# A change to a kernel

A Trainium2 kernel in raw Bass. Each change is traced through the code before it is run; then its result is given, and at the end why.

## The inputs

From the reference program:

~~~python
kernel_name = 'mk_perceiver_d4_seqx_r8_f6c637'
~~~

The reference program's inputs, by name, type and shape:

~~~text
x: float32 [16, 32, 256]
ctx_512: float32 [16, 512, 64]
L0_xattn_Wq: float32 [2048, 256]
L0_xattn_w_kc_q: float32 [16, 128, 192]
L0_xattn_w_kc_kv: float32 [16, 128, 64]
L0_xattn_W_qr: float32 [16, 192, 64]
L0_xattn_W_kr: float32 [16, 64, 64]
L0_xattn_Wo: float32 [256, 2048]
L0_attn_Wq: float32 [256, 256]
L0_attn_bq: float32 [256]
L0_attn_Wk: float32 [256, 256]
L0_attn_bk: float32 [256]
L0_attn_Wv: float32 [256, 256]
L0_attn_bv: float32 [256]
L0_attn_Wo: float32 [256, 256]
L0_attn_bo: float32 [256]
L0_ffn_gate_w: float32 [8, 256]
L0_ffn_w_gate: float32 [8, 256, 176]
L0_ffn_w_up: float32 [8, 256, 176]
L0_ffn_w_down: float32 [8, 176, 256]
L0_ffn_shgate_w: float32 [256]
L0_ffn_shw_gate: float32 [256, 352]
L0_ffn_shw_up: float32 [256, 352]
L0_ffn_shw_down: float32 [352, 256]
L1_xattn_Wq: float32 [256, 256]
L1_xattn_Wkv_expand: float32 [512, 64]
L1_xattn_Wout: float32 [256, 256]
L1_attn_wq: float32 [256, 2048]
L1_attn_bq: float32 [2048]
L1_attn_wk: float32 [256, 512]
L1_attn_bk: float32 [512]
L1_attn_wv: float32 [256, 512]
L1_attn_bv: float32 [512]
L1_attn_wo: float32 [2048, 256]
L1_attn_bo: float32 [256]
L1_ffn_wq_gate: int32 [704, 256]
L1_ffn_s_gate: float32 [704]
L1_ffn_wq_up: int32 [704, 256]
L1_ffn_s_up: float32 [704]
L1_ffn_wq_down: int32 [256, 704]
L1_ffn_s_down: float32 [256]
L2_xattn_Wq: float32 [2048, 256]
L2_xattn_w_kc_q: float32 [16, 128, 192]
L2_xattn_w_kc_kv: float32 [16, 128, 64]
L2_xattn_W_qr: float32 [16, 192, 64]
L2_xattn_W_kr: float32 [16, 64, 64]
L2_xattn_Wo: float32 [256, 2048]
L2_attn_Wq: float32 [256, 256]
L2_attn_Wk: float32 [256, 16]
L2_attn_Wv: float32 [256, 16]
L2_attn_Wo: float32 [256, 256]
L2_attn_bo: float32 [256]
L2_ffn_w1: float32 [704, 256]
L2_ffn_w2: float32 [256, 704]
L2_ffn_w3: float32 [704, 256]
L3_xattn_Wq: float32 [2048, 256]
L3_xattn_w_kc_q: float32 [16, 128, 192]
L3_xattn_w_kc_kv: float32 [16, 128, 64]
L3_xattn_W_qr: float32 [16, 192, 64]
L3_xattn_W_kr: float32 [16, 64, 64]
L3_xattn_Wo: float32 [256, 2048]
L3_attn_in_proj_w: float32 [1288, 256]
L3_attn_conv_w: float32 [768, 4]
L3_attn_conv_b: float32 [768]
L3_attn_dt_bias: float32 [8]
L3_attn_A_log: float32 [8]
L3_attn_D_skip: float32 [8]
L3_attn_norm_w: float32 [512]
L3_attn_out_proj_w: float32 [256, 512]
L3_ffn_w1: float32 [1024, 256]
L3_ffn_w2: float32 [1024, 256]
L3_ffn_w3: float32 [256, 1024]
~~~

## The kernel

This version passes the check below. Parts that the changes do not touch are left out, as marked.

~~~python
from contextlib import ExitStack
import numpy as np
import concourse.bass as bass
from concourse import mybir
F32 = mybir.dt.float32
F32R = mybir.dt.float32r
BF16 = mybir.dt.bfloat16
I32 = mybir.dt.int32
U32 = mybir.dt.uint32
ALU = mybir.AluOpType
ACT = mybir.ActivationFunctionType
AX = mybir.AxisListType
P = 128
BATCH, SEQ, D = 16, 32, 256
TOK = BATCH * SEQ
NT = TOK // P
KD = D // P
LCTX, DC = 512, 64
KT = LCTX // P
H = 16
DCQ, HQ = 192, 96
DH = 128
EPS = 1e-5
EPS_Q = 1e-5
ROUND = 12582912.0
TOP_BITS = -4096
# ... lines 27 to 33 left out
    def settle(self, engine):
        engine.wait_ge(self.sem, self.n)
# ... lines 36 to 38 left out
        def sb(name, width, parts=P, dtype=F32):
            return ctx.enter_context(nc.sbuf_tensor(name, [parts, width], dtype))
        self.x_res = sb("x_res", NT * D)[:, :].rearrange("p (t d) -> p t d", t=NT)
        self.xn = sb("xn", NT * D)[:, :].rearrange("p (t d) -> p t d", t=NT)
        self.xn_t = sb("xn_t", KD * TOK)[:, :].rearrange("p (k n) -> p k n", k=KD)
        self.ctx_keys = sb("ctx_keys", BATCH * LCTX, dtype=F32R)
        self.q_high = sb("q_high", 2 * TOK, dtype=F32R)
        self.q_low = sb("q_low", 2 * TOK, dtype=F32R)
# ... lines 47 to 51 left out
        self.work = sb("work", 7168)
        self.ident = sb("ident", P)
# ... lines 54 to 57 left out
        self.ones = sb("ones", P)
        self.small = sb("small", 256)
        self.bank = [ctx.enter_context(nc.psum_tensor(f"bank{i}", [P, 512], F32)) for i in range(8)]
# ... lines 61 to 82 left out
def cut(ap, at, *shape):
    n = int(np.prod(shape))
    v = ap[:, at:at + n]
    names = "abcde"[:len(shape)]
    if len(shape) == 1:
        return v
    return v.rearrange(f"p ({' '.join(names)}) -> p {' '.join(names)}", **dict(zip(names, shape)))
def start_stage(c):
    nc, d = c.nc, c.dram
    rows = cut(c.ctx_rows, 0, BATCH, KT, DC)
    parts = cut(c.layer_w, 0, BATCH, KT, 2, DC)
# ... lines 94 to 98 left out
    rotated, masked, parted, turned, copied, g_made, g_copied, a_made, a_copied, w_made, w_copied = (
# ... lines 100 to 102 left out
    with nc.Block() as block:
# ... lines 104 to 170 left out
        def _(dve):
            half = DC // 2
            c.arrived(dve, "table")
            for i in range(steps):
                if i < BATCH:
# ... lines 176 to 185 left out
                    if k == KT - 1:
# ... lines 187 to 189 left out
                        dve.tensor_scalar(parts[:, 4 * q:4 * q + 4, :, 0].bitcast(I32), src.bitcast(I32), TOP_BITS, None,
                                          ALU.bitwise_and).then_inc(masked, 1)
# ... lines 192 to 201 left out
        def _(pool):
            c.g(pool.memset(c.ones[:, :], 1.0))
            c.g(pool.memset(c.small[:, 0:4], -0.5))
            for q in range(4):
                pool.wait_ge(masked, q + 1)
                seqs = slice(4 * q, 4 * q + 4)
                pool.tensor_tensor(parts[:, seqs, :, 1], rows[:, seqs], parts[:, seqs, :, 0], ALU.subtract).then_inc(parted, 1)
        @block.scalar
        def _(act):
            for i in range(steps):
                h, n = i - 1, i - 6
                if 0 <= h < H:
# ... lines 214 to 216 left out
                    act.copy(a_sb[h % 2], c.bank[2 + h % 2][:, 0:DC]).then_inc(a_copied, 1)
                if 0 <= n < BATCH:
                    act.wait_ge(turned, n + 1)
                    act.copy(c.ctx_keys[:, n * LCTX:(n + 1) * LCTX], c.bank[6 + n % 2][:, :]).then_inc(copied, 1)
# ... lines 221 to 225 left out
def layer_norm(c):
    nc = c.nc
    eps_added, rstd_ready, normed, turned, copied = c.ln
# ... lines 229 to 235 left out
    with nc.Block() as block:
        @block.vector
        def _(dve):
# ... lines 239 to 246 left out
            dve.tensor_scalar(var, mean_var[:, :, 1], EPS, None, ALU.add).then_inc(eps_added, 1)
            dve.wait_ge(rstd_ready, i + 1)
            for t in range(NT):
                dve.tensor_scalar(c.xn[:, t], c.x_res[:, t], mean_var[:, t, 0:1], rstd[:, t:t + 1],
                                  ALU.subtract, ALU.mult).then_inc(normed, 1)
            dve.wait_ge(turned, 2 * i + 1)
            dve.tensor_copy(c.xn_t[:, 0], c.bank[0][:, :]).then_inc(copied, 1)
        @block.gpsimd
        def _(pool):
# ... lines 256 to 259 left out
            pool.tensor_tensor(rstd, var, c.small[:, 0:4], ALU.pow).then_inc(rstd_ready, 1)
        @block.scalar
        def _(act):
            act.wait_ge(turned, 2 * i + 2)
            act.copy(c.xn_t[:, 1], c.bank[1][:, :]).then_inc(copied, 1)
        @block.tensor
        def _(pe):
            for t in range(NT):
                pe.wait_ge(normed, NT * i + t + 1)
                for k in range(KD):
                    mm = pe.transpose(c.bank[k][:, t * P:(t + 1) * P], c.xn[:, t, k * P:(k + 1) * P], c.ident[:, :])
                    if t == NT - 1:
                        mm.then_inc(turned, 1)
# ... lines 273 to 303 left out
def output_products(c, layer):
# ... lines 305 to 307 left out
    bank = c.bank[0][:, D:2 * D]
# ... lines 309 to 316 left out
    def copy(act, pr):
        act.wait_ge(u_made, pr + 1)
        act.copy(u_all[:, pr], bank).then_inc(u_copied, 1)
    return product, copy, u_copied
def queries_absorbed(c, layer, prefetch):
# ... lines 322 to 327 left out
    with nc.Block() as block:
# ... lines 329 to 343 left out
        def copy_q(eng, copy, pr, odd):
            eng.wait_ge(q_made, pr + 1)
            src = c.bank[6 + pr % 2][DC * odd:DC * odd + DC, :].rearrange("p (b s) -> p b s", b=BATCH)
            for half in range(2):
                copy(q_all[DC * half:DC * half + DC, :, slot(2 * pr + odd)], src).then_inc(q_copied[odd], 1)
# ... lines 349 to 357 left out
def queries_rotated(c, layer, prefetch):
# ... lines 359 to 372 left out
    with nc.Block() as block:
# ... lines 374 to 420 left out
        def _(dve):
            for h in range(H):
# ... lines 423 to 432 left out
                dve.tensor_tensor(out[0], out[0], part[0], ALU.subtract).then_inc(rotated, 1)
                dve.tensor_tensor(out[1], out[1], part[1], ALU.add).then_inc(rotated, 1)
        @block.scalar
        def _(act):
            for i in range(H + 3):
                if i < H:
# ... lines 439 to 447 left out
                    act.copy(qh_sb[i % 2], c.bank[1 + i % 2][:, :]).then_inc(qh_copied, 1)
                h = i - 3
                if h >= 0:
                    act.wait_ge(q_made, h + 1)
                    act.copy(q_all[:, :, slot(h)], c.bank[7][:, :].rearrange("p (b s) -> p b s", b=BATCH)).then_inc(q_copied, 1)
                if i < H and i % 2:
                    u_copy(act, i // 2)
def context_attention(c, layer, prefetch):
    nc = c.nc
    L = f"L{layer}"
    q_all = cut(c.q_area, 0, BATCH, TOK)
    q_high, q_low = (q[:, :].rearrange("p (i n) -> p i n", i=2) for q in (c.q_high, c.q_low))
# ... lines 460 to 464 left out
    def masked(b):
        return cut(c.out_w, 512 * (b % 2), TOK)
    neg_max = cut(c.small, 64, 64)
    sums = cut(c.small, 128, 64)
    inv = cut(c.small, 192, 64)
    rows = cut(c.ctx_rows, 0, BATCH, KT, DC)
    units = 4 * BATCH
    scored, maxed, exped, turned, valued, inverted, normed, mixed_turned, mixed_copied, projected, added = (
        c.stage_sem(f"{L}_{n}") for n in ("scored", "maxed", "exped", "turned", "valued", "inverted",
                                    "normed", "mixed_turned", "mixed_copied", "projected", "added"))
    turned_copied = [c.stage_sem(f"{L}_turned_copied{i}") for i in range(2)]
    q_masked, q_lowed, q_highed = (c.stage_sem(f"{L}_{n}") for n in ("q_masked", "q_lowed", "q_highed"))
    with nc.Block() as block:
# ... lines 478 to 481 left out
        def _(pe):
            def score(n):
# ... lines 484 to 489 left out
                for part in (q_high, q_low):
                    mm = pe.matmul(c.bank[n % 3][:, :], part[:, b % 2, m * P:(m + 1) * P], c.ctx_keys[:, b * LCTX:(b + 1) * LCTX],
                                   start=part is q_high, stop=part is q_low)
                mm.then_inc(scored, 1)
            def turn(n):
                pe.wait_ge(exped, n + 1)
                if n >= 2:
                    pe.wait_ge(turned_copied[n % 2], n // 2)
                for k in range(KT):
                    mm = pe.transpose(c.bank[3 + n % 2][:, k * P:(k + 1) * P], probs[n % 3][:, k * P:(k + 1) * P], c.ident[:, :])
                mm.then_inc(turned, 1)
            def value(n):
                b, m = n // 4, n % 4
                pe.wait_ge(turned_copied[n % 2], n // 2 + 1)
                if m == 0 and b:
                    pe.wait_ge(normed, b)
                for k in range(KT):
                    mm = pe.matmul(c.bank[5][:, m * DC:(m + 1) * DC], probs_t[n % 2][:, k], rows[:, b, k],
                                   start=k == 0, stop=k == KT - 1)
                mm.then_inc(valued, 1)
            def turn_mixed(b):
                pe.wait_ge(normed, b + 1)
                if b:
                    pe.wait_ge(mixed_copied, b)
                for half in range(2):
                    mm = pe.transpose(c.bank[6][:, half * P:(half + 1) * P],
                                      mixed[b % 2][:, half].rearrange("p a d -> p (a d)"), c.ident[:, :])
                mm.then_inc(mixed_turned, 1)
            def project(t):
                pe.wait_ge(mixed_copied, 4 * (t + 1))
                if t:
                    pe.wait_ge(added, t)
# ... lines 522 to 538 stand in the diff
        def mask_and_low(dve, b):
            if b >= 2:
                dve.wait_ge(q_highed, b - 1)
                dve.wait_ge(scored, 4 * (b - 1))
            dve.tensor_scalar(masked(b).bitcast(I32), q_all[:, b].bitcast(I32), TOP_BITS, None, ALU.bitwise_and).then_inc(q_masked, 1)
            dve.wait_ge(q_masked, b + 1)
            dve.tensor_tensor(q_low[:, b % 2], q_all[:, b], masked(b), ALU.subtract).then_inc(q_lowed, 1)
        @block.vector
# ... lines 547 to 553 stand in the diff
                    dve.wait_ge(scored, n + 1)
                    dve.tensor_reduce(neg_max[:, n:n + 1], c.bank[n % 3][:, :], AX.X, ALU.max, negate=True).then_inc(maxed, 1)
                m = n - 2
                if 0 <= m < units and m % 2 == 0:
                    dve.wait_ge(turned, m + 1)
                    if m >= 2:
                        dve.wait_ge(valued, m - 1)
                    dve.tensor_copy(probs_t[0].rearrange("p k n -> p (k n)"), c.bank[3][:, :]).then_inc(turned_copied[0], 1)
                if n % 4 == 3 and n >= 7:
                    b = n // 4 - 1
                    if b < BATCH:
                        dve.wait_ge(exped, 4 * b + 4)
                        dve.reciprocal(inv[:, 4 * b:4 * b + 4], sums[:, 4 * b:4 * b + 4]).then_inc(inverted, 1)
                        dve.wait_ge(inverted, b + 1)
                        dve.wait_ge(valued, 4 * b + 4)
                        if b >= 2:
                            dve.wait_ge(mixed_turned, b - 1)
# ... lines 571 to 578 stand in the diff
                act.wait_ge(scored, 4 * (b - 1))
            act.copy(q_high[:, b % 2], masked(b)).then_inc(q_highed, 1)
        @block.scalar
# ... lines 582 to 588 stand in the diff
                if 0 <= m < units and m % 2:
                    act.wait_ge(turned, m + 1)
                    if m >= 3:
                        act.wait_ge(valued, m - 1)
                    act.copy(probs_t[1].rearrange("p k n -> p (k n)"), c.bank[4][:, :]).then_inc(turned_copied[1], 1)
                if n < units:
                    act.wait_ge(maxed, n + 1)
                    if n >= 3:
                        act.wait_ge(turned, n - 2)
                    act.activation(probs[n % 3], c.bank[n % 3][:, :], ACT.Exp, bias=neg_max[:, n:n + 1],
                                   accum_out=sums[:, n:n + 1]).then_inc(exped, 1)
                if n >= 9 and n % 4 == 2:
# ... lines 601 to 605 left out
                    act.copy(mixed_t[t % 2][:, :, SEQ * (b % 4):SEQ * (b % 4) + SEQ],
# ... lines 607 to 611 left out
def narrow_attention(c, L, w_q, w_kv, w_o, kind, prefetch, group, bias_qkv=None, bias_o=None, context_t=None):
# ... lines 613 to 616 left out
    q_t = cut(c.work, 3072, KD, TOK)
    k_t = cut(c.work, 4096, KD, TOK)
    k_spread = cut(c.q_area, 0, 8, TOK)
# ... lines 620 to 622 left out
    o_t = cut(c.work, 4096, KD, TOK)
    maxes, sums, inv = (cut(c.small, 64 + 64 * i, NT, H) for i in range(3))
    scale = 0.25
    half_rot = {"whole": 8, "part": 4, "none": 0}[kind]
    names = ("projected", "q_rowed", "kv_rowed", "halved", "turned", "turned_copied", "spread", "spread_act", "scored", "shifted",
             "exped", "summed", "weighted", "p_turned", "valued", "gathered", "o_turned", "o_copied", "made", "added", "k_rotated", "q_rotated")
    s = {n: c.stage_sem(f"{L}_{n}") for n in names}
    one_head_kv = kind == "part"
    with nc.Block() as block:
# ... lines 632 to 635 left out
        def _(pe):
            c.arrived(pe, group)
            for t in range(NT):
# ... lines 639 to 641 left out
                tok = slice(t * P, (t + 1) * P)
                bq, bk = c.bank[t % 2], c.bank[2 + t % 2]
                last = bias_qkv is None
                for k in range(KD):
                    pe.matmul(bq[:, 0:D], c.xn_t[:, k, tok], w_q[:, k], start=k == 0, stop=last and k == 1)
                if bias_qkv is not None:
                    pe.matmul(bq[:, 0:D], c.ones[0:1, :], bias_qkv[:, 0:D], start=False, stop=True)
                if context_t is not None:
                    mm = pe.matmul(bk[:, :], context_t[:, tok], w_kv, start=True, stop=True)
                else:
                    n = w_kv.shape[2]
                    for k in range(KD):
                        mm = pe.matmul(bk[:, 0:n], c.xn_t[:, k, tok], w_kv[:, k], start=k == 0, stop=last and k == 1)
# ... lines 655 to 657 left out
            for src, sem, at in ((q_rows, "q_rotated", 4), (k_rows, "k_rotated", 6)):
# ... lines 659 to 663 left out
                for k in range(KD):
                    for t in range(NT):
                        mm = pe.transpose(c.bank[at + k][:, t * P:(t + 1) * P], src[:, t, k * P:(k + 1) * P], c.ident[:, :])
                    mm.then_inc(s["turned"], 1)
            for half in range(2):
                pe.wait_ge(s["spread"], 4 * (half + 1))
                pe.wait_ge(s["spread_act"], 4 * (half + 1))
                if half == 0:
                    pe.wait_ge(s["turned_copied"], 4)
# ... lines 673 to 704 left out
        def rotate(eng, count, x, at, done):
# ... lines 706 to 714 left out
            eng.tensor_tensor(lo, part[0], part[1], ALU.subtract).then_inc(done, 1)
            eng.tensor_tensor(hi, part[2], part[3], ALU.add).then_inc(done, 1)
        @block.vector
        def _(dve):
# ... lines 719 to 732 left out
            for i in (0, 2):
                dve.wait_ge(s["turned"], i + 1)
                dst, bank = ((q_t[:, 0], 4), None, (k_t[:, 0], 6))[i]
                dve.tensor_copy(dst, c.bank[bank][:, :]).then_inc(s["turned_copied"], 1)
            dve.wait_ge(s["turned_copied"], 4)
            for half in range(2):
                if half:
                    dve.wait_ge(s["scored"], 4)
                for h in range(0, 8, 2):
                    dve.tensor_scalar(k_spread[:, h], k_t[:, half], c.head_mask[:, h:h + 1], None, ALU.mult).then_inc(s["spread"], 1)
            for t in range(NT):
# ... lines 744 to 752 left out
                dve.tensor_tensor(dst, src, maxes[:, t].unsqueeze(2).to_broadcast([P, H, SEQ]), ALU.subtract).then_inc(s["shifted"], 1)
# ... lines 754 to 774 left out
        def _(act):
            for t in range(NT):
                act.wait_ge(s["projected"], t + 1)
                act.copy(q_rows[:, t], c.bank[t % 2][:, 0:D]).then_inc(s["q_rowed"], 1)
            for i in (1, 3):
                act.wait_ge(s["turned"], i + 1)
                dst, bank = (None, (q_t[:, 1], 5), None, (k_t[:, 1], 7))[i]
                act.copy(dst, c.bank[bank][:, :]).then_inc(s["turned_copied"], 1)
            act.wait_ge(s["turned_copied"], 4)
            for half in range(2):
                if half:
                    act.wait_ge(s["scored"], 4)
                for h in range(1, 8, 2):
                    act.activation(k_spread[:, h], k_t[:, half], ACT.Copy, scale=c.head_mask[:, h:h + 1]).then_inc(s["spread_act"], 1)
            for t in range(NT):
                act.wait_ge(s["shifted"], t + 1)
                act.activation(probs[:, t], probs[:, t], ACT.Exp, scale=scale).then_inc(s["exped"], 1)
            act.wait_ge(s["scored"], 8)
            for t in range(NT):
                for j in range(4):
                    act.wait_ge(s["valued"], 4 * t + j + 1)
                    lo = SEQ * j
                    act.copy(o_rows[lo:lo + SEQ, t], c.bank[4 * ((t + 1) % 2) + j][lo:lo + SEQ, 0:D]).then_inc(s["gathered"], 1)
            act.wait_ge(s["o_turned"], 2)
            act.copy(o_t[:, 1], c.bank[1][:, :]).then_inc(s["o_copied"], 1)
def grouped_attention(c, prefetch):
    nc = c.nc
    G, L = 4, "L1a"
# ... lines 803 to 812 left out
    maxes, sums, inv = (cut(c.small, 64 + 64 * i, BATCH) for i in range(3))
    bias_q_scaled = c.small[:, 240:256]
    scale = DH ** -0.5
# ... lines 816 to 818 left out
    with nc.Block() as block:
# ... lines 820 to 823 left out
        def _(pe):
            c.arrived(pe, "L1_attn")
            for t in range(NT):
# ... lines 827 to 830 left out
                pe.matmul(c.bank[t % 2][:, :], c.ones[0:1, :], bias_v, start=False, stop=True).then_inc(s["v_made"], 1)
            pe.wait_ge(s["v_copied"], NT)
            for kv in range(G):
                if kv:
                    pe.wait_ge(s["added"], NT * kv)
# ... lines 836 to 856 left out
                mm.then_inc(s["turned"], 1)
                pe.wait_ge(s["turned_copied"], kv + 1)
# ... lines 859 to 867 left out
                for t in range(NT):
                    if t >= 2:
                        pe.wait_ge(s["added"], NT * kv + t - 1)
# ... lines 871 to 878 left out
        def _(dve):
            c.arrived(dve, "L1_attn")
            dve.tensor_scalar(bias_q_scaled, bias_q, scale, None, ALU.mult).then_inc(s["bias_scaled"], 1)
# ... lines 882 to 884 left out
            for kv in range(G):
# ... lines 886 to 888 left out
                dve.tensor_scalar(k_t, c.bank[0][:, :], bias_k[:, kv:kv + 1], None, ALU.add).then_inc(s["k_copied"], 1)
                dve.wait_ge(s["scored"], kv + 1)
                if kv:
                    dve.wait_ge(s["turned"], kv)
# ... lines 893 to 895 left out
                dve.tensor_tensor(probs, src, maxes.unsqueeze(2).to_broadcast([P, BATCH, SEQ]), ALU.subtract).then_inc(s["shifted"], 1)
# ... lines 897 to 902 left out
                dve.wait_ge(s["turned"], kv + 1)
                if kv:
                    dve.wait_ge(s["valued"], 4 * kv)
                dve.tensor_copy(probs_t.rearrange("p t n -> p (t n)"), c.bank[0][:, :]).then_inc(s["turned_copied"], 1)
                for t in range(NT):
                    dve.wait_ge(s["made"], NT * kv + t + 1)
                    if kv:
                        dve.wait_ge(s["added"], NT * (kv - 1) + t + 1)
                    dve.tensor_tensor(c.x_res[:, t], c.x_res[:, t], c.bank[1 + t % 2][:, 0:D], ALU.add).then_inc(s["added"], 1)
        @block.scalar
        def _(act):
            act.wait_ge(s["bias_scaled"], 1)
            for kv in range(G):
                for g in range(G):
# ... lines 917 to 920 left out
                    act.activation(q_t[:, :, g], c.bank[1 + h % 2][:, :].rearrange("p (b s) -> p b s", b=BATCH), ACT.Identity,
                                   bias=bias_q_scaled[:, h:h + 1], scale=scale).then_inc(s["q_copied"], 1)
# ... lines 923 to 930 left out
HE = 176
HC = HE // 2
def gated_experts(c, L, experts, w_gate_up, w_down, weight_of, prepare):
    nc = c.nc
    silu = [cut(c.work, 256 * i, HE) for i in range(2)]
# ... lines 936 to 939 left out
    units = NT * experts
    with nc.Block() as block:
# ... lines 942 to 948 left out
        def _(pe):
            prepare["tensor"](pe)
            def up(n):
                t, e = divmod(n, experts)
                if n >= 3:
                    pe.wait_ge(s["gated"], n - 2)
                for k in range(KD):
                    mm = pe.matmul(c.bank[n % 3][:, 0:2 * HE], c.xn_t[:, k, t * P:(t + 1) * P], w_gate_up(e, k),
                                   start=k == 0, stop=k == 1)
                mm.then_inc(s["made"], 1)
            def turn(n):
                pe.wait_ge(s["gated"], n + 1)
                if n >= 2:
                    pe.wait_ge(s["turned_copied"], n - 1)
                for half in range(2):
                    mm = pe.transpose(c.bank[3 + n % 2][0:HC, half * P:(half + 1) * P], hidden[n % 2][:, half], c.ident[:, :])
                mm.then_inc(s["turned"], 1)
            def down(n):
                t, e = divmod(n, experts)
                pe.wait_ge(s["turned_copied"], n + 1)
                if e == 0 and t >= 2:
                    pe.wait_ge(s["added"], t - 1)
                for half in range(2):
                    mm = pe.matmul(c.bank[5 + t % 2][:, 0:D], hidden_t[n % 2][:, half], w_down(e, half),
                                   start=e == 0 and half == 0, stop=e == experts - 1 and half == 1)
                mm.then_inc(s["downed"], 1)
# ... lines 975 to 982 left out
        def _(dve):
            prepare["vector"](dve)
            for n in range(units + 3):
                if n < units:
                    t, e = divmod(n, experts)
                    dve.wait_ge(s["silued"], n + 1)
                    if n >= 2:
                        dve.wait_ge(s["turned"], n - 1)
                    up = c.bank[n % 3][:, HE:2 * HE]
                    out = hidden[n % 2].rearrange("p a b -> p (a b)")
                    weight = weight_of(t, e)
                    if weight is None:
                        dve.tensor_tensor(out, silu[n % 2], up, ALU.mult).then_inc(s["gated"], 1)
                    else:
                        dve.scalar_tensor_tensor(out, silu[n % 2], weight, up, ALU.mult, ALU.mult).then_inc(s["gated"], 1)
                if n >= 3 and (n - 3) % experts == experts - 1:
                    t = (n - 3) // experts
                    dve.wait_ge(s["downed"], (t + 1) * experts)
                    dve.tensor_tensor(c.x_res[:, t], c.x_res[:, t], c.bank[5 + t % 2][:, 0:D], ALU.add).then_inc(s["added"], 1)
        @block.scalar
        def _(act):
            prepare["scalar"](act)
            for n in range(units + 2):
                if n < units:
                    act.wait_ge(s["made"], n + 1)
                    if n >= 2:
                        act.wait_ge(s["gated"], n - 1)
                    act.activation(silu[n % 2], c.bank[n % 3][:, 0:HE], ACT.Silu).then_inc(s["silued"], 1)
                m = n - 2
                if m >= 0:
                    act.wait_ge(s["turned"], m + 1)
                    if m >= 2:
                        act.wait_ge(s["downed"], m - 1)
                    act.copy(hidden_t[m % 2].rearrange("p a b -> p (a b)"), c.bank[3 + m % 2][0:HC, 0:2 * P]).then_inc(s["turned_copied"], 1)
def nothing(engine):
    pass
def mixture(c, prefetch):
    w_gu = cut(c.layer_w, 2048, KD, 10, 2, HE)
    w_dn = cut(c.out_w, 0, 10, 2, D)[0:HC]
# ... lines 1022 to 1043 left out
    def vector(dve):
# ... lines 1045 to 1050 left out
        dve.tensor_tensor(logits[:, :, 0:8], all_logits[:, :, 0:8], col[:, 0].unsqueeze(2).to_broadcast([P, NT, 8]),
                          ALU.subtract).then_inc(logits_ready, 1)
        dve.tensor_scalar(logits[:, :, 8], all_logits[:, :, 8], -1.0, None, ALU.mult).then_inc(logits_ready, 1)
        dve.wait_ge(exped, 1)
        v(dve.tensor_reduce(col[:, 1], logits[:, :, 0:8], AX.X, ALU.add))
        v(dve.tensor_scalar(col[:, 2], logits[:, :, 8], 1.0, None, ALU.add))
# ... lines 1057 to 1069 left out
        v(dve.tensor_tensor(col[:, 5], chosen[:, :, 0], chosen[:, :, 1], ALU.add))
# ... lines 1071 to 1080 left out
        v(dve.tensor_tensor(weights[:, :, 0:8], weights[:, :, 0:8], second, ALU.add))
# ... lines 1082 to 1085 left out
    gated_experts(c, "L0f", 10, lambda e, k: w_gu[:, k, e], lambda e, half: w_dn[:, e, half],
                  lambda t, e: weights[:, t, e:e + 1],
                  {"sync": sync, "gpsimd": nothing, "tensor": tensor, "vector": vector, "scalar": scalar})
def scaled_integers(c, prefetch):
    w_gu, w_dn = cut(c.q_area, 4096, KD, 2, 4 * HE), cut(c.layer_w, 6144, 8, D)[0:HC]
# ... lines 1091 to 1097 left out
    def vector(dve):
        c.arrived(dve, "L1_ffn")
        c.arrived(dve, "L1_scales")
        for k in range(KD):
            w = w_gu[:, k].rearrange("p a b -> p (a b)")
            dve.scalar_tensor_tensor(w, w.bitcast(I32), 128.0, s_gu, ALU.subtract, ALU.mult).then_inc(ready, 1)
        dve.scalar_tensor_tensor(w_dn, w_dn.bitcast(I32), 128.0, s_dn.unsqueeze(1).to_broadcast([HC, 8, D]),
                                 ALU.subtract, ALU.mult).then_inc(ready, 1)
    gated_experts(c, "L1f", 4, lambda e, k: w_gu[:, k, :, e * HE:(e + 1) * HE],
                  lambda e, half: w_dn[:, 2 * e + half], lambda t, e: None,
                  {"sync": sync, "gpsimd": nothing, "tensor": lambda pe: pe.wait_ge(ready, 3), "vector": vector, "scalar": nothing})
def quantised_ffn(c, layer, prefetch):
    nc = c.nc
# ... lines 1111 to 1117 stand in the diff
        w_up = cut(c.q_area, 0, 2 * F)[:, :].bitcast(BF16).rearrange("p (k g f) -> p k g f", k=KD, g=2)
        w_dn = cut(c.q_area, 2 * F, FT * D // 2).bitcast(BF16).rearrange("p (a d) -> p a d", a=FT)[0:KF]
        ident = c.q_area[:, 2500:2564].bitcast(BF16)
        xq = cut(c.work, 0, 512).bitcast(BF16).rearrange("p (t d) -> p t d", t=NT)
        xq_t = cut(c.work, 512, 512).bitcast(BF16).rearrange("p (k n) -> p k n", k=KD)
# ... lines 1123 to 1143 stand in the diff
        xg = x if groups == 1 else x.rearrange("p (g n) -> p g n", g=groups)
        v(dve.tensor_reduce(maxes, xg, AX.X, ALU.max, apply_absolute_value=True))
        v.settle(dve)
        v(dve.tensor_scalar(maxes, maxes, EPS_Q, None, ALU.max))
        v.settle(dve)
        v(dve.reciprocal(mul, maxes))
        v.settle(dve)
        v(dve.tensor_scalar(mul, mul, 127.0, None, ALU.mult))
        v.settle(dve)
        if groups == 1:
            v(dve.tensor_scalar(tmp, x, mul, ROUND, ALU.mult, ALU.add))
            v.settle(dve)
            dve.tensor_scalar(out, tmp, ROUND, 127.0, ALU.subtract, ALU.min).then_inc(done, 1)
        else:
            tg = tmp.rearrange("p (g n) -> p g n", g=groups)
            v(dve.tensor_tensor(tg, xg, mul.unsqueeze(2).to_broadcast([P, groups, size]), ALU.mult))
            v.settle(dve)
            v(dve.tensor_scalar(tmp, tmp, 127.0, -127.0, ALU.min, ALU.max))
            v(dve.tensor_scalar(maxes, maxes, 1.0 / 127.0, None, ALU.mult))
            v.settle(dve)
            v(dve.tensor_scalar(tmp, tmp, ROUND, None, ALU.add))
            v.settle(dve)
            dve.scalar_tensor_tensor(out.rearrange("p (g n) -> p g n", g=groups), tg, ROUND,
                                     maxes.unsqueeze(2).to_broadcast([P, groups, size]), ALU.subtract, ALU.mult).then_inc(done, 1)
    with nc.Block() as block:
# ... lines 1169 to 1216 stand in the diff
            for g in range(2):
# ... lines 1218 to 1224 stand in the diff
            if ternary:
                v(dve.tensor_scalar(mean, mean, EPS_Q, None, ALU.max))
                v.settle(dve)
# ... lines 1228 to 1246 stand in the diff
                    dve.tensor_scalar(back, x_max.rearrange("p t g -> p (t g)"), mean[:, g:g + 1], None, ALU.mult).then_inc(s["scales_ready"], 1)
# ... lines 1248 to 1255 stand in the diff
                    dve.wait_ge(s["silued"], n + 1)
# ... lines 1257 to 1301 stand in the diff
    J = CONV // P
    w_in, w_out = cut(c.layer_w, 0, KD, 1288), cut(c.layer_w, 2576, 4, D)
    conv_w, conv_b = cut(c.layer_w, 3600, J, TAPS), cut(c.layer_w, 3624, J)
    dt_bias, a_log, d_skip = (cut(c.layer_w, 3640 + 8 * i, NH) for i in range(3))
    norm_w = cut(c.layer_w, 3664, DI)
    z_gate = cut(c.work, 0, NT, DI)
    xbc = cut(c.work, 2048, J, TOK)
    cb = cut(c.work, 5120, P)
    before, upto = cut(c.work, 5248, P), cut(c.work, 5376, P)
    pad = [cut(c.q_area, 560 * i, BATCH, SEQ + 3) for i in range(2)]
    conv = [cut(c.q_area, 1120 + 512 * i, BATCH, SEQ) for i in range(2)]
# ... lines 1313 to 1320 left out
    names = ("z_made", "z_done", "xbc_made", "padded", "convolved", "silued", "dt_made", "low", "exped", "u", "ln", "dA_ready",
             "cb_made", "x_turned", "steps", "seg_made", "decayed", "mixed", "cb_masked", "xdt", "y_made", "y_gated", "squared",
             "eps_added", "rstd", "normed", "y_turned", "y_copied", "made", "added", "zeroed", "a_exped", "x_rowed")
    s = {n: c.stage_sem(f"L3a_{n}") for n in names}
    with nc.Block() as block:
# ... lines 1326 to 1330 left out
        def _(pe):
            c.arrived(pe, "L3_attn")
            c.arrived(pe, "masks")
            for t in range(NT):
                for k in range(KD):
                    mm = pe.matmul(c.bank[7][:, t * NH:(t + 1) * NH], c.xn_t[:, k, t * P:(t + 1) * P], w_in[:, k, DI + CONV:],
                                   start=k == 0, stop=k == 1)
            mm.then_inc(s["dt_made"], 1)
            for t in range(NT):
                if t >= 2:
                    pe.wait_ge(s["z_done"], t - 1)
                for k in range(KD):
                    mm = pe.matmul(c.bank[t % 2][:, :], c.xn_t[:, k, t * P:(t + 1) * P], w_in[:, k, 0:DI], start=k == 0, stop=k == 1)
                mm.then_inc(s["z_made"], 1)
            for j in range(J):
                if j >= 2:
                    pe.wait_ge(s["padded"], j - 1)
                for k in range(KD):
                    mm = pe.matmul(c.bank[2 + j % 2][:, :], w_in[:, k, DI + j * P:DI + (j + 1) * P], c.xn_t[:, k], start=k == 0, stop=k == 1)
                mm.then_inc(s["xbc_made"], 1)
            pe.wait_ge(s["silued"], J)
            for t in range(NT):
                tok = slice(t * P, (t + 1) * P)
                if t:
                    pe.wait_ge(s["cb_masked"], t)
                pe.matmul(c.bank[1][:, 0:P], xbc[:, 4, tok], xbc[:, 5, tok], start=True, stop=True).then_inc(s["cb_made"], 1)
                if t:
                    pe.wait_ge(s["x_rowed"], t)
                for j in range(4):
                    mm = pe.transpose(c.bank[2][:, j * P:(j + 1) * P], xbc[:, j, tok], c.ident[:, :])
# ... lines 1361 to 1381 left out
                if t:
                    pe.wait_ge(s["added"], t)
# ... lines 1384 to 1387 left out
        def _(pool):
            for i in range(2):
                pool.memset(pad[i], 0.0).then_inc(s["zeroed"], 1)
            for t in range(NT):
                pool.wait_ge(s["eps_added"], t + 1)
                pool.tensor_tensor(sq[:, 2:3], sq[:, 1:2], c.small[:, 0:1], ALU.pow).then_inc(s["rstd"], 1)
        @block.vector
        def _(dve):
# ... lines 1396 to 1404 left out
            dve.tensor_scalar(u, e, 1.0, None, ALU.add).then_inc(s["u"], 1)
# ... lines 1406 to 1425 left out
            for j in range(J):
                dve.wait_ge(s["padded"], j + 1)
                if j >= 2:
                    dve.wait_ge(s["silued"], j - 1)
# ... lines 1430 to 1440 left out
            dve.wait_ge(s["silued"], J)
            c.arrived(dve, "masks")
            for t in range(NT):
# ... lines 1444 to 1468 left out
                dve.tensor_tensor(y, c.bank[5][:, :], x_rows, ALU.add).then_inc(s["y_gated"], 1)
# ... lines 1470 to 1473 left out
                dve.tensor_scalar(sq[:, 1:2], sq[:, 0:1], 1.0 / DI, EPS, ALU.mult, ALU.add).then_inc(s["eps_added"], 1)
# ... lines 1475 to 1477 left out
                dve.tensor_tensor(c.x_res[:, t], c.x_res[:, t], c.bank[7][:, 0:D], ALU.add).then_inc(s["added"], 1)
        @block.scalar
        def _(act):
# ... lines 1481 to 1486 left out
            for t in range(NT):
                act.wait_ge(s["z_made"], t + 1)
                act.activation(z_gate[:, t], c.bank[t % 2][:, :], ACT.Silu).then_inc(s["z_done"], 1)
            act.wait_ge(s["zeroed"], 2)
            for j in range(J + 1):
                if j < J:
# ... lines 1493 to 1495 left out
                    act.copy(pad[j % 2][:, :, 3:], c.bank[2 + j % 2][:, :].rearrange("p (b s) -> p b s", b=BATCH)).then_inc(s["padded"], 1)
                if j:
                    act.wait_ge(s["convolved"], j)
                    act.activation(xbc[:, j - 1].rearrange("p (b s) -> p b s", b=BATCH), conv[(j - 1) % 2], ACT.Silu).then_inc(s["silued"], 1)
            for t in range(NT):
# ... lines 1501 to 1503 left out
                for half in range(2):
                    act.activation(decay[:, 4 * half:4 * half + 4].rearrange("p h l -> p (h l)"), c.bank[3 + half][:, :], ACT.Exp).then_inc(s["decayed"], 1)
# ... lines 1506 to 1510 left out
                act.copy(y_t, c.bank[6][:, :]).then_inc(s["y_copied"], 1)
# ... lines 1512 to 1540 left out
def load_layer2(c, sp):
# ... lines 1542 to 1545 left out
    up = cut(c.layer_w, 1088, KD, 2, 704)
    c.load(sp, "L2_ffn", (up[:, :, 0], d["L2f_W1"].rearrange("(k p) n -> p k n", p=P)), (up[:, :, 1], d["L2f_W3"].rearrange("(k p) n -> p k n", p=P)),
           (cut(c.layer_w, 1088 + 2816, 8, D)[0:88], d["L2f_W2"].rearrange("(a p) n -> p a n", p=88)))
def load_layer3(c, sp):
# ... lines 1550 to 1555 left out
    up = cut(c.layer_w, 4400, KD, 2, 1024)
    c.load(sp, "L3_ffn", (up[:, :, 0], d["L3f_W1"].rearrange("(k p) n -> p k n", p=P)), (up[:, :, 1], d["L3f_W2"].rearrange("(k p) n -> p k n", p=P)),
           (cut(c.layer_w, 4400 + 4096, 8, D), d["L3f_W3"].rearrange("(a p) n -> p a n", p=P)))
def build(nc, dram, out, stages=12):
    with ExitStack() as ctx:
# ... lines 1561 to 1609 left out
        with nc.Block() as block:
            @block.sync
            def _(sp):
                sp.dma_start(out.rearrange("(t p) d -> p t d", p=P), c.x_res).then_inc(stored, 16)
# ... lines 1614 to 1638 left out
def laid_out(inputs):
# ... lines 1640 to 1658 left out
    up = np.concatenate([v["L0_ffn_w_up"], v["L0_ffn_shw_up"].reshape(D, 2, HE).transpose(1, 0, 2)])
# ... lines 1660 to 1690 left out
~~~

## The check

Each version is built for the chip and then run in the instruction-level simulator with its race detector on. The run must end, and the outputs must be finite and agree with the reference within bounds. A version can fail by a data race, a semaphore race, a deadlock, NaN or inf, wrong values, a read of memory that it has not written, or a refusal by the build. The simulator fills memory that was never written with NaN and refuses most reads of bytes that still belong to an earlier tile. The race detector takes semaphore waits and drains, with what follows from them, as order. Queue order serves between TensorE's matmuls and transposes, except in the row-tile case below; on another engine it does not order a compute instruction's write after an earlier compute instruction's read, whatever the distance. It also counts as data races, when nothing orders them, two engines on one PSUM bank and 32-partition quadrant, reads included; two matmuls from different row tiles of one tiling mode into one bank and quadrant; and two Pool instructions in which different Q7 cores both read or both write the same 16 partitions, the cores being counted from each operand's start partition. A wait on an engine's compute instruction covers its earlier compute instructions. Most reads of SBUF or PSUM bytes last written under another tensor's name are refused, padding included.

## Change 1, to the kernel above

~~~diff
--- before.py
+++ after.py
@@ -522,17 +522,17 @@
                 for pr in range(8):
                     mm = pe.matmul(c.bank[7][:, 0:D], mixed_t[t % 2][:, pr], u_all[:, pr], start=pr == 0, stop=pr == 7)
                 mm.then_inc(projected, 1)
-            for n in range(units + 9):
+            for n in range(units + 10):
                 if n < units:
                     score(n)
                 if 2 <= n < units + 2:
                     turn(n - 2)
                 if 4 <= n < units + 4:
                     value(n - 4)
-                if n >= 9 and n % 4 == 1:
+                if 9 <= n < units + 9 and n % 4 == 1:
                     turn_mixed(n // 4 - 2)
-                if n >= 22 and (n - 22) % 16 == 0:
-                    project((n - 22) // 16)
+                if n >= 23 and (n - 23) % 16 == 0:
+                    project((n - 23) // 16)
         def add(dve, t):
             dve.wait_ge(projected, t + 1)
             dve.tensor_tensor(c.x_res[:, t], c.x_res[:, t], c.bank[7][:, 0:D], ALU.add).then_inc(added, 1)
@@ -547,7 +547,7 @@
         def _(dve):
             for b in range(2):
                 mask_and_low(dve, b)
-            for n in range(units + 9):
+            for n in range(units + 10):
                 if n % 4 == 0 and n and n // 4 + 1 < BATCH:
                     mask_and_low(dve, n // 4 + 1)
                 if n < units:
@@ -571,8 +571,8 @@
                         dve.tensor_tensor(mixed[b % 2].rearrange("p h a d -> p (h a) d"),
                                           c.bank[5][:, 0:4 * DC].rearrange("p (m d) -> p m d", m=4),
                                           inv[:, 4 * b:4 * b + 4].unsqueeze(2).to_broadcast([P, 4, DC]), ALU.mult).then_inc(normed, 1)
-                if n >= 24 and (n - 24) % 16 == 0:
-                    add(dve, (n - 24) // 16)
+                if n >= 25 and (n - 25) % 16 == 0:
+                    add(dve, (n - 25) // 16)
         def high(act, b):
             act.wait_ge(q_masked, b + 1)
             if b >= 2:
@@ -582,7 +582,7 @@
         def _(act):
             for b in range(2):
                 high(act, b)
-            for n in range(units + 9):
+            for n in range(units + 10):
                 if n % 4 == 1 and n > 1 and n // 4 + 1 < BATCH:
                     high(act, n // 4 + 1)
                 m = n - 3
@@ -1111,7 +1111,6 @@
     L, ternary = f"L{layer}f", layer == 2
     F = 704 if ternary else 1024
     KF, FT, CH = F // 8, 8, F // 2
-    dt = BF16 if ternary else F32
     at = 1088 if ternary else 4400
     raw_up, raw_dn = cut(c.layer_w, at, KD, 2, F), cut(c.layer_w, at + 4 * F, FT, D)[0:KF]
     if ternary:
@@ -1123,21 +1122,23 @@
         hq = cut(c.work, 3072, F // 2).bitcast(BF16)
         hq_t = cut(c.work, 4096, FT * P // 2).bitcast(BF16).rearrange("p (a n) -> p a n", a=FT)[0:KF]
     else:
-        w_up, w_dn, ident = raw_up, raw_dn, c.ident[:, :]
-        xq, xq_t = c.xn, c.xn_t
+        w_up, w_dn, ident = cut(c.ctx_keys, 0, KD, 2, F), raw_dn, c.ident[:, :]
+        xq = c.xn
+        x_masked = cut(c.work, 0, KD, TOK)
+        x_high, x_low = (q[:, :].rearrange("p (k n) -> p k n", k=KD) for q in (c.q_high, c.q_low))
         hq = cut(c.work, 3072, F)
         hq_t = cut(c.work, 4096, FT, P)
     h_rows = cut(c.work, 1024, F)
     scratch = cut(c.work, 2048, 1024)
-    silu = cut(c.work, 5120, CH)
-    wide = cut(c.work, 5632, 1408)
+    silu = [cut(c.work, 5120 + 512 * i, CH) for i in range(2)]
     gx, gh = (1, 1) if ternary else (D // 64, F // 64)
     x_max, x_mul = cut(c.small, 64, NT, gx), cut(c.small, 80, NT, gx)
     h_max, h_mul = cut(c.small, 96, gh), cut(c.small, 112, gh)
     sums, mean, inv_mean = c.small[:, 128:131], c.small[:, 132:135], c.small[:, 136:139]
-    back_1, back_3, back_2 = c.small[:, 140:144], c.small[:, 144:148], c.small[:, 148:149]
+    back_1, back_3, back_2 = c.small[:, 140:144], c.small[:, 144:148], c.small[:, 148:152]
     names = ("weights_summed", "summed", "weights_ready", "x_ready", "turned", "turned_copied", "made", "silued", "gated",
-             "h_ready", "h_turned", "h_copied", "downed", "added", "scales_ready")
+             "h_ready", "h_turned", "h_copied", "downed", "added", "scales_ready", "x_masked",
+             "x_lowed", "x_highed", "rounded")
     s = {n: c.stage_sem(f"{L}_{n}") for n in names}
     def quantise(dve, out, x, maxes, mul, groups, size, tmp, done):
         v = c.v
@@ -1169,48 +1170,68 @@
         @block.sync
         def _(sp):
             prefetch(sp)
+        def bank_of(i, rows=P):
+            return c.bank[i][0:rows, 0:256].bitcast(BF16) if ternary else c.bank[i][0:rows, :]
         @block.tensor
         def _(pe):
-            pe.wait_ge(s["weights_summed"], 3)
-            pe.matmul(c.bank[7][:, 0:3], c.ones[:, :], sums, start=True, stop=True).then_inc(s["summed"], 1)
-            tdt = dt
-            for t in range(NT):
-                pe.wait_ge(s["x_ready"], (t + 1) + (1 if ternary else 0))
-                for k in range(KD):
-                    out = c.bank[k][:, :] if tdt == F32 else c.bank[k][:, 0:256].bitcast(BF16)
-                    mm = pe.transpose(out[:, t * P:(t + 1) * P], xq[:, t, k * P:(k + 1) * P], ident)
-                    if t == NT - 1:
-                        mm.then_inc(s["turned"], 1)
-            pe.wait_ge(s["turned_copied"], 2)
-            pe.wait_ge(s["weights_ready"], 3)
-            for t in range(NT):
+            def up(t):
+                tok = slice(t * P, (t + 1) * P)
+                operands = [xq_t[:, :, tok]] if ternary else [x_high[:, :, tok], x_low[:, :, tok]]
                 for j in range(2):
                     n = 2 * t + j
                     if n >= 2:
                         pe.wait_ge(s["gated"], n - 1)
                     for g in range(2):
-                        for k in range(KD):
-                            mm = pe.matmul(c.bank[2 * (n % 2) + g][:, 0:CH], xq_t[:, k, t * P:(t + 1) * P],
-                                           w_up[:, k, g, j * CH:(j + 1) * CH], start=k == 0, stop=k == 1)
+                        terms = [(x[:, k], w_up[:, k, g, j * CH:(j + 1) * CH]) for x in operands for k in range(KD)]
+                        for i, (x, w) in enumerate(terms):
+                            mm = pe.matmul(c.bank[2 * (n % 2) + g][:, 0:CH], x, w, start=i == 0, stop=i == len(terms) - 1)
                     mm.then_inc(s["made"], 1)
+            def turn(t):
                 pe.wait_ge(s["h_ready"], t + 1)
                 if t:
                     pe.wait_ge(s["h_copied"], 2 * t)
                 for half in range(2):
                     for a in range(4 * half, 4 * half + 4):
-                        bank = c.bank[4 + half][0:KF, :]
-                        bank = bank if tdt == F32 else bank[:, 0:256].bitcast(BF16)
-                        mm = pe.transpose(bank[:, (a % 4) * P:(a % 4 + 1) * P], hq[:, a * KF:(a + 1) * KF], ident)
+                        mm = pe.transpose(bank_of(4 + half, KF)[:, (a % 4) * P:(a % 4 + 1) * P], hq[:, a * KF:(a + 1) * KF], ident)
                     mm.then_inc(s["h_turned"], 1)
+            def down(t):
                 pe.wait_ge(s["h_copied"], 2 * (t + 1))
                 if t:
                     pe.wait_ge(s["added"], t)
                 for a in range(FT):
                     mm = pe.matmul(c.bank[6][:, 0:D], hq_t[:, a], w_dn[:, a], start=a == 0, stop=a == FT - 1)
                 mm.then_inc(s["downed"], 1)
+            for t in range(NT):
+                pe.wait_ge(s["x_ready"], (t + 1) + (1 if ternary else 0))
+                for k in range(KD):
+                    mm = pe.transpose(bank_of(k)[:, t * P:(t + 1) * P], xq[:, t, k * P:(k + 1) * P], ident)
+                    if t == NT - 1:
+                        mm.then_inc(s["turned"], 1)
+            pe.wait_ge(s["weights_summed"], 3)
+            pe.matmul(c.bank[7][:, 0:3], c.ones[:, :], sums, start=True, stop=True).then_inc(s["summed"], 1)
+            if ternary:
+                pe.wait_ge(s["turned_copied"], 2)
+            else:
+                pe.wait_ge(s["x_lowed"], 2)
+                pe.wait_ge(s["x_highed"], 2)
+            pe.wait_ge(s["weights_ready"], 3)
+            up(0)
+            for t in range(NT):
+                if t + 1 < NT:
+                    up(t + 1)
+                turn(t)
+                down(t)
         @block.vector
         def _(dve):
             v = c.v
+            def add(t):
+                dve.wait_ge(s["downed"], t + 1)
+                dve.scalar_tensor_tensor(c.x_res[:, t], c.bank[6][:, 0:D], back_2[:, t:t + 1] if ternary else mean[:, 2:3],
+                                         c.x_res[:, t], ALU.mult, ALU.add).then_inc(s["added"], 1)
+            if ternary:
+                dve.tensor_copy(ident, c.ident[:, :]).then_inc(s["x_ready"], 1)
+            for t in range(NT):
+                quantise(dve, xq[:, t], c.xn[:, t], x_max[:, t], x_mul[:, t], gx, 64, scratch[:, 0:D], s["x_ready"])
             c.arrived(dve, f"L{layer}_ffn")
             v(dve.memset(sums, 0.0))
             v.settle(dve)
@@ -1218,7 +1239,15 @@
                 dve.tensor_reduce(sums[:, g:g + 1], raw_up[:, :, g], AX.XY, ALU.add, apply_absolute_value=True).then_inc(s["weights_summed"], 1)
             dve.tensor_reduce(sums[0:KF, 2:3], raw_dn, AX.XY, ALU.add, apply_absolute_value=True).then_inc(s["weights_summed"], 1)
             if ternary:
-                dve.tensor_copy(ident, c.ident[:, :]).then_inc(s["x_ready"], 1)
+                dve.wait_ge(s["turned"], 1)
+                dve.tensor_copy(xq_t[:, 0], bank_of(0)).then_inc(s["turned_copied"], 1)
+            else:
+                for k in range(KD):
+                    dve.wait_ge(s["turned"], k + 1)
+                    dve.tensor_scalar(x_masked[:, k].bitcast(I32), c.bank[k][:, :].bitcast(I32), TOP_BITS, None,
+                                      ALU.bitwise_and).then_inc(s["x_masked"], 1)
+                    dve.wait_ge(s["x_masked"], k + 1)
+                    dve.tensor_tensor(x_low[:, k], c.bank[k][:, :], x_masked[:, k], ALU.subtract).then_inc(s["x_lowed"], 1)
             dve.wait_ge(s["summed"], 1)
             v(dve.tensor_scalar(mean, c.bank[7][:, 0:3], 1.0 / (F * D), None, ALU.mult))
             v.settle(dve)
@@ -1228,19 +1257,10 @@
                 v(dve.reciprocal(inv_mean, mean))
                 v.settle(dve)
                 for g in range(3):
-                    rows = KF if g == 2 else P
-                    parts = [(w_up[:, k, g], raw_up[:, k, g]) for k in range(KD)] if g < 2 else [(w_dn[:, 2 * i:2 * i + 2].rearrange("p a d -> p (a d)"), raw_dn[:, 2 * i:2 * i + 2].rearrange("p a d -> p (a d)")) for i in range(4)]
-                    for i, (out, w) in enumerate(parts):
-                        v(dve.tensor_scalar(w, w, inv_mean[0:rows, g:g + 1], ROUND, ALU.mult, ALU.add))
-                        v.settle(dve)
-                        v(dve.tensor_scalar(w, w, ROUND, 1.0, ALU.subtract, ALU.min))
-                        v.settle(dve)
-                        op = dve.tensor_scalar(out, w, -1.0, None, ALU.max)
-                        op.then_inc(s["weights_ready"], 1) if i == len(parts) - 1 else v(op)
-                v.settle(dve)
-            for t in range(NT):
-                quantise(dve, xq[:, t], c.xn[:, t], x_max[:, t], x_mul[:, t], gx, 64, scratch[:, 0:D], s["x_ready"])
-            if ternary:
+                    w, rows = (raw_up[:, :, g], P) if g < 2 else (raw_dn, KF)
+                    v(dve.tensor_scalar(w, w, inv_mean[0:rows, g:g + 1], 1.0, ALU.mult, ALU.min))
+                    v.settle(dve)
+                    dve.tensor_scalar(w, w, -1.0, ROUND, ALU.max, ALU.add).then_inc(s["rounded"], 1)
                 v(dve.tensor_scalar(x_max.rearrange("p t g -> p (t g)"), x_max.rearrange("p t g -> p (t g)"), 1.0 / 127.0, None, ALU.mult))
                 v.settle(dve)
                 for back, g in ((back_1, 0), (back_3, 1)):
@@ -1248,8 +1268,6 @@
                 dve.wait_ge(s["scales_ready"], 2)
             else:
                 dve.tensor_scalar(x_max[:, 0, 0:1], mean[:, 0:1], 1.0, None, ALU.mult).then_inc(s["scales_ready"], 2)
-            dve.wait_ge(s["turned"], 1)
-            dve.tensor_copy(xq_t[:, 0], c.bank[0][:, :] if dt == F32 else c.bank[0][:, 0:256].bitcast(BF16)).then_inc(s["turned_copied"], 1)
             for t in range(NT):
                 for j in range(2):
                     n = 2 * t + j
@@ -1257,45 +1275,54 @@
                     if n >= 2 and j == 0:
                         dve.wait_ge(s["h_ready"], t)
                     back = back_3[:, t:t + 1] if ternary else mean[:, 1:2]
-                    dve.scalar_tensor_tensor(h_rows[:, j * CH:(j + 1) * CH], c.bank[2 * (n % 2) + 1][:, 0:CH], back, silu,
+                    dve.scalar_tensor_tensor(h_rows[:, j * CH:(j + 1) * CH], c.bank[2 * (n % 2) + 1][:, 0:CH], back, silu[n % 2],
                                              ALU.mult, ALU.mult).then_inc(s["gated"], 1)
                 dve.wait_ge(s["gated"], 2 * t + 2)
                 if t:
                     dve.wait_ge(s["h_turned"], 2 * t)
                 quantise(dve, hq, h_rows, h_max, h_mul, gh, 64, scratch[:, 0:F], s["h_ready"])
                 if ternary:
-                    v(dve.tensor_scalar(back_2, h_max, mean[:, 2:3], 1.0 / 127.0, ALU.mult, ALU.mult))
+                    v(dve.tensor_scalar(back_2[:, t:t + 1], h_max, mean[:, 2:3], 1.0 / 127.0, ALU.mult, ALU.mult))
                     v.settle(dve)
-                dve.wait_ge(s["downed"], t + 1)
-                dve.scalar_tensor_tensor(c.x_res[:, t], c.bank[6][:, 0:D], back_2 if ternary else mean[:, 2:3], c.x_res[:, t],
-                                         ALU.mult, ALU.add).then_inc(s["added"], 1)
-                dve.wait_ge(s["added"], t + 1)
+                if t:
+                    add(t - 1)
+            add(NT - 1)
         @block.scalar
         def _(act):
-            if not ternary:
+            if ternary:
+                act.wait_ge(s["turned"], 2)
+                act.copy(xq_t[:, 1], bank_of(1)).then_inc(s["turned_copied"], 1)
+                for g in range(3):
+                    out, w = (w_up[:, :, g], raw_up[:, :, g]) if g < 2 else (w_dn, raw_dn)
+                    act.wait_ge(s["rounded"], g + 1)
+                    act.activation(out, w, ACT.Copy, bias=-ROUND).then_inc(s["weights_ready"], 1)
+            else:
                 c.arrived(act, f"L{layer}_ffn")
+                for k in range(KD):
+                    act.activation(w_up[:, k].rearrange("p g f -> p (g f)"), raw_up[:, k].rearrange("p g f -> p (g f)"), ACT.Sign).then_inc(s["weights_ready"], 1)
+                for k in range(KD):
+                    act.wait_ge(s["x_masked"], k + 1)
+                    act.copy(x_high[:, k], x_masked[:, k]).then_inc(s["x_highed"], 1)
                 act.wait_ge(s["weights_summed"], 3)
-                for k in range(KD):
-                    act.activation(raw_up[:, k].rearrange("p g f -> p (g f)"), raw_up[:, k].rearrange("p g f -> p (g f)"), ACT.Sign).then_inc(s["weights_ready"], 1)
                 act.activation(raw_dn.rearrange("p a d -> p (a d)"), raw_dn.rearrange("p a d -> p (a d)"), ACT.Sign).then_inc(s["weights_ready"], 1)
-            act.wait_ge(s["turned"], 2)
-            act.copy(xq_t[:, 1], c.bank[1][:, :] if dt == F32 else c.bank[1][:, 0:256].bitcast(BF16)).then_inc(s["turned_copied"], 1)
             act.wait_ge(s["scales_ready"], 2)
-            for t in range(NT):
+            def silus(t):
                 for j in range(2):
                     n = 2 * t + j
                     act.wait_ge(s["made"], n + 1)
-                    if n:
-                        act.wait_ge(s["gated"], n)
+                    if n >= 2:
+                        act.wait_ge(s["gated"], n - 1)
                     back = back_1[:, t:t + 1] if ternary else mean[:, 0:1]
-                    act.activation(silu, c.bank[2 * (n % 2)][:, 0:CH], ACT.Silu, scale=back).then_inc(s["silued"], 1)
+                    act.activation(silu[n % 2], c.bank[2 * (n % 2)][:, 0:CH], ACT.Silu, scale=back).then_inc(s["silued"], 1)
+            silus(0)
+            for t in range(NT):
+                if t + 1 < NT:
+                    silus(t + 1)
                 for half in range(2):
                     act.wait_ge(s["h_turned"], 2 * t + half + 1)
                     if t:
                         act.wait_ge(s["downed"], t)
-                    bank = c.bank[4 + half][0:KF, :]
-                    bank = bank if dt == F32 else bank[:, 0:256].bitcast(BF16)
-                    act.copy(hq_t[:, 4 * half:4 * half + 4].rearrange("p a n -> p (a n)"), bank).then_inc(s["h_copied"], 1)
+                    act.copy(hq_t[:, 4 * half:4 * half + 4].rearrange("p a n -> p (a n)"), bank_of(4 + half, KF)).then_inc(s["h_copied"], 1)
 def mamba(c, prefetch):
     nc = c.nc
     DI, NS, HD, NH, CONV, TAPS = 512, 128, 64, 8, 768, 4
~~~

### Trace

1. Hunks in the diff's order.
   - Attention: the PE, DVE and ACT loops run `units + 10` = 74 trips. `turn_mixed` gains an upper bound, `project` moves from n=22+16t to 23+16t, and `add` moves from 24+16t to 25+16t. Bank 7 and `projected`, `added`, `mixed_copied` are involved.
   - FFN set-up: `dt` and `wide` go. On layer 3 `w_up` becomes `ctx_keys` (F32R), with `x_masked` in `work` 0..1024 and `x_high`/`x_low` in `q_high`/`q_low`. `silu` becomes two buffers and `back_2` four columns. Four semaphores are new.
   - PE: split into `up`, `turn`, `down`, with `up(t+1)` ahead of `turn(t)`. The x transposes come before the sums matmul.
   - DVE: quantise first, then the sums, then the x copy or split. Ternary rounding is halved, and `add(t-1)` comes one trip late.
   - ACT: ternary final subtraction, Sign into `w_up`, `x_high` copies, and `silus(t+1)` early.

2. Attention loop ends. With n up to 73, `project` runs at 23, 39, 55, 71 and `add` at 25, 41, 57, 73, four each. n=73 has n%4==1, and `9 <= n < units + 9` stops `turn_mixed(16)`. On DVE, `n % 4 == 3` at n=71 gives b=16, stopped by `if b < BATCH`. ACT's `n % 4 == 2` is last true at 70, as before.

3. Can the later `project` wait for ever? `project(0)` at PE trip 23 needs `mixed_copied` 4. ACT's copy branch is reached at trips 10, 14, 18, 22, and trip 22 needs `mixed_turned` from PE trip 21. ACT's `maxed` 23 needs `score(22)`, already issued. `add(0)` follows at DVE trip 25. At t=3 the trips are 71 and 73. `added` still guards bank 7. Lines 601 to 605 are left out; the margin over the next use of that `mixed_t` slot, at trip 42, stays wide.

4. Space and overlap on layer 3, F=1024, CH=512. `x_masked` takes 0..1024, `h_rows` 1024..2048, `scratch` 2048..3072, `hq` to 4096, `hq_t` to 5120, and the two `silu` 5120..5632 and 5632..6144, of 7168. `w_up` needs 2·2·1024 = 4096 of the 8192 columns of `ctx_keys`. `x_high` needs 1024, exactly the width of `q_high`. `back_2` takes 148..152, past `back_3`. Nothing overlaps.

5. Who writes the new operands, and are they legal? ACT writes `w_up` by Sign, typed F32R; ACT writes `x_high`; DVE writes `x_low`. Both matmul operands are F32R, and `score` pairs the same tensors, with a 128-column lhsT and 512-column rhs. `x_masked` is an int32 `bitwise_and` reading PSUM, a 4-byte read that VectorE may make. The Trainium skill, on VectorE scalar operands and raw-bit mode, says bit operations pass raw bits. `x_low` takes one PSUM and one SBUF tensor. The PSUM page of the Trainium skill limits a VectorE instruction to one PSUM tensor input, which holds here.

6. Values. Each up product sums high·w and low·w over two k with `start=i == 0` and `stop=i == 3`. w is ±1 or 0, exact in the narrow format, and the split is the one the scores use. Ternary: min(w·inv,1), then max −1 plus ROUND, then ACT `Copy` with `bias=-ROUND`. Clipping to ±1 before rounding equals rounding then clipping. The ROUND sum is stored as fp32, the subtraction is exact, and −1, 0, 1 fit bf16. The skill's ScalarE page allows an immediate bias in scale·in + bias.

7. Are in-place writes of the raw weights ordered after the sums read them? DVE reads `raw_up` in the reduces (`weights_summed`), PE waits for 3 and posts `summed`, and DVE waits `summed` before the first `tensor_scalar(w, w, ...)`. On layer 3 ACT's Sign of `raw_up` only reads it, so going before `weights_summed` is harmless. The in-place Sign of `raw_dn` stands behind `act.wait_ge(s["weights_summed"], 3)`. In ternary, ACT reads w after `rounded` g+1, and DVE does not touch that w again.

8. Start-up deadlock? DVE posts `x_ready` 4 (5 in ternary, with `ident`) before any wait on PE. PE transposes, posts `turned` 1 and 2, then waits `weights_summed` 3. DVE reaches its reduces without PE, then waits `turned`, then `summed`. ACT on layer 3 waits `x_masked`, which DVE posts before `summed`. PE's `x_lowed` 2, `x_highed` 2 and `weights_ready` 3 (2+1) are all posted. In ternary, three `rounded` give three `weights_ready`. No cycle.

9. Banks 0 and 1. `up(0)` overwrites the transposes there. DVE's reads of bank k end in `x_lowed` k+1 (in ternary, `turned_copied` 2 covers DVE and ACT). The masking read is earlier on DVE, so the wait covers it. While DVE reads bank 0, PE may write bank 1, then 7: other banks.

10. Pipeline by hand.
   - `up(0)`: n=0 on banks 0/1, n=1 on banks 2/3.
   - `up(1)`: n=2 waits `gated` 1, n=3 waits `gated` 2. ACT's n=0 read is covered, since DVE gated it after `silued` 1.
   - ACT `silus(1)`: n=2 waits `gated` 1 before reusing `silu[0]`.
   - `turn(0)` waits `h_ready` 1; ACT copies; `down(0)`.
   - t=1: DVE needs `silued` 3, 4, then `h_turned` 2, quantises, then `add(0)`. PE `up(2)` waits `gated` 3, 4, which precede that quantise. `down(1)` waits `h_copied` 4 and `added` 1, both reachable.
   - t=3: no `up`; `add(2)` follows quantise(3), `down(3)` waits `added` 3, and `add(3)` closes. No loop.

11. Removing `dve.wait_ge(s["added"], t + 1)` drops a DVE order. What relied on it? `h_rows` and `h_max` are rewritten by trip t, and quantise(t−1)'s last op reads both. `if n >= 2 and j == 0: dve.wait_ge(s["h_ready"], t)` waits for exactly that op. `scratch` is rewritten after the same wait. In the x quantises, `scratch` is written only after the next quantise's first `v.settle`, which covers the earlier read, and `x_max[:, t]` differs per t. `hq` waits `h_turned` 2t. `hq_t` waits `downed` t. Banks 4/5 wait `h_copied` 2t. Bank 6 waits `added` t.

12. Late `add` and `back_2`. `add(t-1)` uses column t−1, written a trip earlier and settled, so trip t's write of column t does not disturb it. Ternary reads `h_max` for `back_2` and settles before the next reduce. Was the old single column the danger? The four columns remove it.

13. `ctx_keys` and the q buffers after layer 3: only `start_stage` writes the keys in the printed lines, and earlier readers sit in other Blocks. The prefetch bodies are left out; the printed FFN loads target `layer_w`, not these.

14. Weighing. No fault was found. The riskiest new access is PE's `up` reading `ctx_keys` as Sign weights and overwriting banks 0/1; `pe.wait_ge(s["weights_ready"], 3)` and the `x_lowed`/`x_highed` waits close it. Residual doubt lies in the immediate-bias `Copy` and the narrow-format precision. The forecast is a pass.

Verdict before the run: it passes the check (chance of passing: 87 in 100).

### Result

The version passed the check.

## Why change 1 passed

A near version deadlocked:

~~~text
DeadlockException: Deadlock detected!
simulate(): machine quiescent with 5 timeline(s) still parked — deadlock:
  Core 0: PE is stuck at I-1920 (EventSemaphore, just before kernel.py:515): s1_L0_normed (Sem146) is 16 and must be >= 17. Everything found on this core that adds to it has run; DVE I-2323 (TensorTensor, kernel.py:571) is the last in program order.
  Core 0: DVE is stuck at I-2701 (EventSemaphore, just before kernel.py:242): barrier_Pool_Activation_PE_DVE_SP_release (Sem97) is 0 and must be >= 1. PL I-2706 (EventSemaphore, just before kernel.py:257) would add 4, but comes 1 instruction after I-2705, where PL is stuck; 25 more instructions would add to it.
[cut]
~~~

From that version to this one:

~~~diff
--- before.py
+++ after.py
@@ -530,5 +530,5 @@
                 if 4 <= n < units + 4:
                     value(n - 4)
-                if n >= 9 and n % 4 == 1:
+                if 9 <= n < units + 9 and n % 4 == 1:
                     turn_mixed(n // 4 - 2)
                 if n >= 23 and (n - 23) % 16 == 0:
~~~

The weakest place is the longer PE loop. It is the DVE loop that needs the added trip, so that the late `add` still gets its fourth one; PE, whose last `project` is at n = 71, is given the same trip count. `if n >= 25 and (n - 25) % 16 == 0` is true at n = 25, 41, 57 and 73, so the trip count grows to `units + 10` = 74. On PE, n = 73 also has n % 4 == 1. The old test `n >= 9 and n % 4 == 1` would therefore call `turn_mixed(73 // 4 - 2)`, which is `turn_mixed(16)`. Its first line is `pe.wait_ge(normed, b + 1)`, a wait for 17.

DVE increments `normed` once per b, under `if b < BATCH`, so 16 times. The bound `9 <= n < units + 9` stops at n = 72; the last call is at n = 69, b = 15.

The near version differs from this one in that test alone. Its message names it: PE stuck with `s1_L0_normed` at 16 needing 17, every adder found on this core already run, DVE I-2323 the last. DVE got through its own part of the stage to a barrier just before kernel.py:242, a line of `layer_norm`; Pool, stuck earlier, likely waits there because PE never arrives (the message is cut).

The deciding rule, that a wait above the total of all increments never ends, comes from the code and the message.

On a chip. No chip run of this version is shown, and a pass in the simulator leaves that open.

The trace in hindsight. Step 2 decided it: n = 73, n % 4 == 1, and the bound that "stops `turn_mixed(16)`". Its other counts recompute: `project` at 23, 39, 55, 71, and b = 16 at n = 71.

Step 11 is false in "quantise(t−1)'s last op reads both". With groups that op reads `tg` and `maxes`; in ternary it reads `tmp`. `h_rows` is read by earlier ops of the same quantise. The wait on `h_ready` covers those too, so its conclusion stands.

Steps 3 and 13 rest partly on left-out lines: the `mixed_copied` body and the prefetch bodies. The pass settles, for the simulator, the doubts of step 14 about `bias=-ROUND` and the precision.

To carry over. When a shared pipelined loop is lengthened so that one late action gets its last trip, run the added trip through every other modulo test in the body, and compare each wait it would issue with the total of increments.
